# A change to a kernel

A Trainium2 kernel in raw Bass. Each change is traced through the code before it is run; then its result is given, and at the end why.

## The inputs

From the reference program:

~~~python
kernel_name = 'mk_seq_postln_d1_jaxref_r8_4b2c8f'
~~~

The reference program's inputs, by name, type and shape:

~~~text
L0_attn_hidden: float32 [4, 1024, 128]
L0_attn_norm1_w: float32 [128]
L0_attn_norm2_w: float32 [128]
L0_attn_g_wq: float32 [128, 128]
L0_attn_g_kv_down: float32 [128, 32]
L0_attn_g_k_up: float32 [32, 32]
L0_attn_g_v_up: float32 [32, 32]
L0_attn_g_wo: float32 [128, 128]
L0_attn_l_wq: float32 [128, 128]
L0_attn_l_wk: float32 [128, 32]
L0_attn_l_wv: float32 [128, 32]
L0_attn_l_wo: float32 [128, 128]
L0_ffn_sg_w: float32 [256, 128]
L0_ffn_su_w: float32 [256, 128]
L0_ffn_sd_w: float32 [128, 256]
L0_ffn_router_w: float32 [8, 128]
L0_ffn_routing_bias: float32 [8]
L0_ffn_wg: float32 [8, 256, 128]
L0_ffn_wu: float32 [8, 256, 128]
L0_ffn_wd: float32 [8, 128, 256]
~~~

## The kernel

This version passes the check below. Parts that the changes do not touch are left out, as marked.

~~~python
from contextlib import ExitStack
import concourse.bass as bass
from concourse import mybir
F32 = mybir.dt.float32
U32 = mybir.dt.uint32
F16 = mybir.dt.float16
ALU = mybir.AluOpType
ACT = mybir.ActivationFunctionType
AX = mybir.AxisListType
P = 128
D = 128
HEADS, GROUPS, HD = 16, 4, 8
REP = HEADS // GROUPS
B, S = 4, 1024
TPB = S // P
TILES = B * TPB
WINDOW = 32
CT = 4
CN = CT * P
CHUNKS = TILES // CT
QK = (HEADS + GROUPS) * HD
KV = GROUPS * HD
PROJ = QK + KV
VW = 32
EXPERTS, FF = 8, 256
UNITS = (1 + EXPERTS) * FF // P
WEIGHTS = 2 * FF + FF // P * D
EXPERT_LOADS, LOCAL_LOADS = 5, 5
RMS_EPS, LN_EPS = 1e-6, 1e-5
BANK = 512
# ... lines 31 to 33 left out
SLOT_COLS = 2 * BANK
RING_SLOTS, PROB_SLOTS = 2, 6
SIDES = 2
LAG, SHUT_LAG, BAND_LAG, MASK_AT = 2, 4, 4, 2
KEYS = 32
BLOCKS_OF_KEYS = S // KEYS
GAIN = 2.0 ** 11
PARTS = 2
QUARTERS = PARTS * PARTS
TURNED = REP + 1
# ... lines 44 to 46 left out
VALUE_BATCHES, QUERY_BATCHES = 3, 3
SHARES = 3
FINAL = SHARES - 1
SHARE_CHUNKS = (4, 2, 2)
SHARE_TILES = tuple(CT * n for n in SHARE_CHUNKS)
TILES_SO_FAR = tuple(sum(SHARE_TILES[:n + 1]) for n in range(SHARES))
SHARE_FIRST = (0,) + TILES_SO_FAR[:-1]
# ... lines 54 to 61 left out
LATE = CHUNKS - 1
TO_ROW, FIRST_EXPERT, GAIN, WEIGHT = range(D, D + 4)
ROW = D + 4
# ... lines 65 to 109 left out
class Steps:
    def __init__(self, engine, steps, semaphore, value):
        self.engine, self.steps, self.semaphore, self.value = engine, steps, semaphore, value
    def __call__(self, name, instruction, *operands):
        before = self.value(nth(self.steps, name) - 1)
        if not isinstance(before, int) or before:
            self.engine.wait_ge(self.semaphore, before)
        instruction(*operands).then_inc(self.semaphore, 1)
def picked(part, name):
    return nth(P_DVE[part], name)
# ... lines 120 to 125 left out
    v["scan"] = [sb(f"scan{p}", [P, SCAN + most, EXPERTS]) for p in range(2)]
# ... lines 127 to 132 left out
def choose(dve, st, v, part, p_dve, ranked, stage):
    step = Steps(dve, P_DVE[part], p_dve, lambda n: n)
# ... lines 135 to 139 left out
    prob, is_, place, pick1, others, pick2, picks, slot = (
        v[n][:, 0:tiles, :] for n in ("prob", "is_", "place", "pick1", "others", "pick2", "picks", "slot"))
    top1, first, top2, total, slot1, slot2 = (
        v[n][:, 0:tiles] for n in ("top1", "first", "top2", "total", "slot1", "slot2"))
    scan, ends, rank = v["scan"], v["ends"], st["rank"]
# ... lines 145 to 147 left out
    expert, block, start, jump, taken = v["expert"][:, of_stage], v["block"][:, 0:positions], v["start"], v["jump"], v["taken"]
# ... lines 149 to 178 left out
        step("totals", dve.tensor_copy, scan[0][:, SCAN:SCAN + tiles, :], ranked[1])
# ... lines 180 to 190 left out
        step("slot1", dve.tensor_reduce, slot1, is_, AX.X, ALU.add)
# ... lines 192 to 233 left out
        step("expert", dve.tensor_reduce, expert, owners, AX.X, ALU.add)
        step("weights_at", dve.tensor_scalar, expert, expert, float(EXPERTS - 1), 1.0, ALU.min, ALU.add)
# ... lines 236 to 247 left out
        step("gain", dve.tensor_tensor, top1, top1, top2, ALU.subtract)
        step("weight1", dve.tensor_tensor, marked[:, of_part, GAIN], top1, total, ALU.mult)
def slot_order():
    order, step, local = [], 0, iter((1, b, qt) for b in range(B) for qt in range(TPB))
# ... lines 252 to 274 left out
def attention_layers(nc, st):
    x, ident, ident_half, band, select = (st[k] for k in ("x", "ident", "ident_half", "band", "select"))
# ... lines 277 to 282 left out
    for n, (tile, kt, pair, step) in enumerate(order):
# ... lines 284 to 300 left out
    slots = [(position[tile], kt, pair) for tile, kt, pair, _ in order]
# ... lines 302 to 325 left out
    before = {}
    for q in sorted(range(QTILES), key=first_weighed.get):
        before[q] = next((p for p in sorted(range(QTILES), key=first_weighed.get, reverse=True)
                          if bank_of[p] == bank_of[q] and first_weighed[p] < first_weighed[q]), None)
# ... lines 330 to 382 left out
    with ExitStack() as ctx:
        def sb(name, shape, dt=F32):
            return ctx.enter_context(nc.sbuf_tensor(name, shape, dt))
        def ps(name, shape, dt=F32):
            return ctx.enter_context(nc.psum_tensor(name, shape, dt))
        def sem(name):
            return ctx.enter_context(nc.semaphore(name))
# ... lines 390 to 392 left out
        prob = sb("prob", [P, PROB_SLOTS * SLOT_COLS])
# ... lines 394 to 400 left out
        def scores_at(n, at_col, width):
            first = n % RING_SLOTS * SLOT_COLS + at_col
            return ps_s[:, first:first + width]
        def probs_at(n, at_col, width):
            first = n % PROB_SLOTS * SLOT_COLS + at_col
# ... lines 406 to 425 left out
        pairs = sb("pairs", [P, CT, TURNED, GROUPS, QUARTERS, HD], F16)
        r_in, r_tokens = (sb(n, [P, CT, D]) for n in ("r_in", "r_tokens"))
        r_stats, r_moments, r_rstd = sb("r_stats", [P, CT, 6]), sb("r_moments", [P, CT, 2]), sb("r_rstd", [P, CT])
        choice, half = st["choice"], st["half"]
# ... lines 430 to 444 left out
        p_dve, p_exped, p_ranked = (st[n] for n in ("p_dve", "p_exped", "p_ranked"))
# ... lines 446 to 449 left out
        def after(engine, semaphore, value):
            if value > 0:
                engine.wait_ge(semaphore, value)
# ... lines 453 to 485 left out
        def _(sp):
            for b in range(1, B):
                of = slice(b * TPB, (b + 1) * TPB)
                sp.dma_start(x[:, of, :], st["hidden_tiles"][:, of, :]).then_inc(st["x_loaded"][b], 16)
# ... lines 490 to 495 left out
            for e in range(EXPERTS):
                sp.wait_ge(scored, CLEAR_ROWS_EVERY * (e + 1))
                sp.dma_start(x_blocks[e * CAPACITY:(e + 1) * CAPACITY, :],
                             blank[e:e + 1, :].to_broadcast([CAPACITY, P * ROW])).then_inc(rows_cleared, 16)
            sp.dma_start(x_blocks[EXPERTS * CAPACITY:X_BLOCKS, :], blank[EXPERTS:2 * EXPERTS, :]).then_inc(rows_cleared, 16)
            for k, chunk in enumerate(ROUTED):
                after(sp, r_dve, route_value(k - 1, "sum"))
                sp.dma_start(r_in[:], st["hidden_tiles"][:, tiles_of(chunk), :]).then_inc(r_loaded, 16)
            sp.wait_ge(rows_cleared, 16 * ROWS_CLEARED)
        @block.gpsimd
        def _(pool):
            newest, sent = [], [0]
            def issued(semaphore, value):
                newest[:] = [(semaphore, value)]
# ... lines 510 to 519 left out
            def scale(chunk, k):
                pool.wait_ge(summed, SUM * (k + 1))
                after(pool, xt_turned, k)
                pool.tensor_tensor(xn[:], x[:, tiles_of(chunk), :], rstd[:].unsqueeze(2).to_broadcast([P, CT, D]),
                                   ALU.mult).then_inc(xn_ready, 1)
                issued(xn_ready, k + 1)
            def add(chunk, k):
                pool.wait_ge(rope, rope_value(k, 1, "sine_odd"))
                after(pool, norm, norm_value(k - 1, "normed"))
                pool.tensor_tensor(roped[:], roped[:], tsin[:], ALU.add).then_inc(roped_ready, 1)
                issued(roped_ready, k + 1)
            def square_heads(chunk, k):
                pool.wait_ge(roped_ready, k + 1)
                after(pool, split, SPLITS * k)
                pool.tensor_tensor(sqh[:], roped[:], roped[:], ALU.mult).then_inc(head_squared, 1)
                issued(head_squared, k + 1)
            def pair_parts(chunk, k):
                pool.wait_ge(split, SPLITS * (k + 1))
                for i in range(PARTS):
                    pool.tensor_copy(pairs[:, :, REP, :, PARTS + i, :], pairs[:, :, REP, :, 1 - i, :]
                                     ).then_inc(paired, 1)
                to_heads = pairs[:, :, 0:REP].rearrange("p t s g i d -> p t (s g) (i d)")
                pool.tensor_copy(to_heads[:, :, :, PARTS * HD:], to_heads[:, :, :, 0:PARTS * HD]).then_inc(paired, 1)
                issued(paired, PAIRINGS * (k + 1))
            def spread_keys(chunk, k):
                _, b, c = chunk
                pool.wait_ge(parts_out, turn_value(k, TURNS - 1))
# ... lines 547 to 553 stand in the diff
                    pool.tensor_copy(kd[b % 2][rows, blocks, rows],
                                     k_rows[rows, :].rearrange("p (m n) -> p m n", n=KEYS)
                                     ).then_inc(keys_out, 1)
                pool.wait_ge(keys_out, GROUPS * (local_number[chunk] + 1))
            def clear_values(b):
                pool.memset(st["va"][b][:], 0.0).then_inc(values_cleared, 1)
                pool.wait_ge(values_cleared, 2 * b - 1)
                pool.memset(st["va"][b][:, :, :, HD:HD + 1], 1.0).then_inc(values_cleared, 1)
            def make_band():
# ... lines 563 to 565 left out
                for n in range(2):
                    for g in range(GROUPS):
                        rows = half_band[g * KEYS:(g + 1) * KEYS, :]
                        pool.affine_select(out=rows, in_=rows, compare_op=ALU.is_ge, fill=0.0,
# ... lines 570 to 572 left out
                def repeat(to, at_col, of, n, width):
                    pool.tensor_copy(to[:, at_col:at_col + n * width].rearrange("p (n w) -> p n w", w=width),
                                     of.unsqueeze(1).to_broadcast([P, n, width])).then_inc(band_made, 1)
# ... lines 576 to 597 left out
            def make_route():
# ... lines 599 to 601 left out
                for p in range(2):
                    pool.memset(choice["scan"][p][:], 0.0).then_inc(route_made, 1)
                    pool.memset(choice["ends"][p][:], 0.0).then_inc(route_made, 1)
                pool.wait_ge(st["experts_loaded"], 16 * EXPERT_LOADS)
                pool.memset(choice["taken"][:], 0.0).then_inc(route_made, 1)
                pool.tensor_copy(st["marked"][:, :, TO_ROW], st["ids"][:]).then_inc(route_made, 1)
                pool.tensor_copy(choice["base"][:], st["first_slots"]).then_inc(route_made, 1)
# ... lines 609 to 616 left out
            def send(chunk, k, i):
                part = chosen_after[k]
                if i == 0:
                    pool.wait_ge(rows_cleared, 16 * ROWS_CLEARED)
                    pool.wait_ge(route_made, ROUTE_MADE)
                    pool.wait_ge(p_dve[part], picked(part, "index2"))
                    pool.wait_ge(r_dve, route_value(k, TOKEN))
# ... lines 624 to 631 stand in the diff
                if s in CLEAR_VALUES_AT:
                    clear_values(CLEAR_VALUES_AT[s])
                if s == BAND_AT:
                    make_band()
                if s in CLEAR_BLOCKS_AT:
# ... lines 637 to 643 left out
        def _(act):
            def invert(chunk, k):
                act.wait_ge(summed, SUM * k + 2)
                after(act, xn_ready, k)
# ... lines 648 to 655 left out
            def attend(s):
# ... lines 657 to 662 left out
                act.activation(probs_at(n, 0, SLOT_COLS), scores_at(n, 0, SLOT_COLS), ACT.Exp,
                               scale=HD ** -0.5 / GAIN ** 2).then_inc(exped, 1)
# ... lines 665 to 676 left out
        def _(dve):
            def refine(value, of, spare, semaphore, done, gain=1.0):
# ... lines 679 to 682 left out
                for n, (instruction, *operands) in enumerate(steps):
                    if n:
                        dve.wait_ge(semaphore, done + n)
                    instruction(*operands).then_inc(semaphore, 1)
            def sum_squares(chunk, k):
# ... lines 688 to 690 left out
                dve.tensor_scalar(mean[:], mean[:], 1.0 / D, RMS_EPS, ALU.mult, ALU.add).then_inc(summed, 1)
# ... lines 692 to 694 left out
            def move_tokens(chunk, k):
                if chunk[0] and not local_number[chunk]:
                    dve.wait_ge(st["local_loaded"], 16 * LOCAL_LOADS)
                dve.wait_ge(xt_turned, k + 1)
                after(dve, projected, 2 * k)
                dve.tensor_scalar(xt[:], side_tokens(chunk), st["norm_w"][chunk[0]][:], None, ALU.mult
                                  ).then_inc(xt_ready, 1)
            def rotate(chunk, k, h):
# ... lines 703 to 713 left out
                dve.tensor_tensor(roped[:, cols].rearrange("p (t h d) -> p t h d", t=2, d=HD),
                                  pq.rearrange("p t (h d) -> p t h d", d=HD), cs, ALU.mult).then_inc(rope, 1)
                out = tsin[:, cols].rearrange("p (t h i two) -> p t h i two", t=2, i=HD // 2, two=2)
                sn = sin[:, tile:tile + 2, :].rearrange("p t (i two) -> p t i two", two=2)
                for to in range(2):
                    dve.tensor_tensor(out[:, :, :, :, to], half[:, :, :, :, 1 - to],
                                      sn[:, :, :, to].unsqueeze(2).to_broadcast([P, 2, QK // HD, HD // 2]),
                                      ALU.mult).then_inc(rope, 1)
# ... lines 722 to 732 left out
            def move_values(chunk, k):
# ... lines 734 to 740 left out
                for g in range(GROUPS):
                    rows = slice(g * KEYS, (g + 1) * KEYS)
                    dve.tensor_copy(blocks[rows, :, :, g * VW:g * VW + HD],
                                    side_values(chunk)[rows, :, :, g * HD:(g + 1) * HD]).then_inc(values_out, 1)
            def sum_heads(chunk, k):
# ... lines 746 to 748 left out
                dve.tensor_scalar(hs[:], hs[:], 1.0 / HD, RMS_EPS, ALU.mult, ALU.add).then_inc(norm, 1)
            def normalise(chunk, k):
# ... lines 751 to 753 left out
                dve.tensor_tensor(heads(sqh[:]), heads(roped[:]),
                                  hi[:].unsqueeze(2).to_broadcast([P, CT * QK // HD, HD]),
                                  ALU.mult).then_inc(norm, 1)
# ... lines 757 to 763 left out
            def move_parts(chunk, k, j):
# ... lines 765 to 774 left out
                first = c * CN + j * 2 * P
                dve.tensor_copy(qs[b % QUERY_BATCHES][:, :, first:first + 2 * P], side_parts(chunk, j)).then_inc(parts_out, 1)
# ... lines 777 to 781 left out
            def heads_of(q):
# ... lines 783 to 786 left out
                dve.tensor_tensor(on[:].rearrange("p b r d -> p r b d"), sums[:, :, :, 0:HD],
                                  rden[:].unsqueeze(3).to_broadcast([P, REP, P // VW, HD]),
                                  ALU.mult).then_inc(heads_ready, 1)
# ... lines 790 to 814 left out
            def route_add(chunk, k):
# ... lines 816 to 818 left out
                of = x[:, tiles_of(chunk), :]
# ... lines 820 to 827 left out
            def route_token(chunk, k):
                dve.wait_ge(r_powered, k + 1)
                for t in range(CT):
                    of = x[:, tiles_of(chunk).start + t, :]
                    route_step(k)(f"token{t}", dve.tensor_scalar, of, of, r_moments[:, t, 0:1], r_rstd[:, t:t + 1],
                                  ALU.subtract, ALU.mult)
            def route_bias(chunk, k):
# ... lines 835 to 838 left out
                first = k * CT - SHARE_FIRST[part]
# ... lines 840 to 856 left out
        def _(pe):
            side_free = [None] * SIDES
            def take_side(bank, semaphore, value):
                if side_free[bank]:
                    pe.wait_ge(*side_free[bank])
                side_free[bank] = (semaphore, value)
            def turn_tokens(chunk, k):
                pe.wait_ge(xn_ready, k + 1)
                take_side(bank_for[chunk, "turn_tokens"], xt_ready, k + 1)
                for t in range(CT):
                    last = pe.transpose(side_tokens(chunk)[:, t * P:(t + 1) * P], xn[:, t, :], ident[:])
                last.then_inc(xt_turned, 1)
            def project_tokens(chunk, k, h):
# ... lines 870 to 873 left out
                for t in range(2):
                    at_col = (2 * h + t) * P
                    last = pe.matmul(side_projected(chunk, h)[:, t, 0:PROJ], xt[:, at_col:at_col + P],
                                     st["wall"][chunk[0]][:], start=True, stop=True)
                last.then_inc(projected, 1)
            def turn_values(chunk, k):
# ... lines 880 to 883 left out
                for b in range(4):
                    last = pe.matmul(side_values(chunk)[:, b], select[:, b].rearrange("p g n -> p (g n)"), v_rows[:],
                                     start=True, stop=True)
                last.then_inc(values_turned, 1)
            def turn_parts(chunk, k, j):
                pe.wait_ge(paired, PAIRINGS * (k + 1))
                take_side(bank_for[chunk, "turn_parts", j], parts_out, turn_value(k, j))
                if j == TURNS - 1:
                    for t in range(CT):
                        last = pe.transpose(side_keys(chunk)[:, t * P:(t + 1) * P],
                                            pairs[:, t, REP].rearrange("p g i d -> p (g i d)"), ident_half[:])
                else:
                    for t in range(2):
                        for r in range(REP):
                            last = pe.transpose(side_parts(chunk, j)[:, r, t * P:(t + 1) * P],
                                                pairs[:, 2 * j + t, r].rearrange("p g i d -> p (g i d)"), ident_half[:])
                last.then_inc(turned, 1)
            def route_turn(chunk, k):
                pe.wait_ge(r_dve, route_value(k, TOKEN))
                take_side(bank_for[chunk, "route_turn"], r_moved, k + 1)
                for t in range(CT):
                    last = pe.transpose(side_route(chunk)[:, t * P:(t + 1) * P], x[:, tiles_of(chunk).start + t, :], ident[:])
                last.then_inc(r_turned, 1)
            def route_logits(chunk, k):
# ... lines 908 to 911 left out
                for t in range(CT):
                    last = pe.matmul(side_logits(chunk)[:, t, :], r_tokens[:, t, :], st["w_router"][:], start=True, stop=True)
                last.then_inc(r_logits, 1)
            def choose_rank(chunk, k):
# ... lines 916 to 918 left out
                pe.wait_ge(p_dve[part], picked(part, "picks"))
# ... lines 920 to 922 left out
            def score(n):
# ... lines 924 to 931 left out
                if layer:
                    blocks = key_blocks(qt)
                    for m, (kb, at_query, width, at_col) in enumerate(blocks):
                        first = qt * P + at_query
                        last = pe.matmul(scores_at(n, at_col, REP * width).rearrange("p (r q) -> p r q", r=REP),
                                         kd[b % 2][:, kb, :], qs[b % QUERY_BATCHES][:, :, first:first + width], start=True,
                                         stop=True)
                    last.then_inc(scored, 1)
                    return
                for j in range(2):
                    g = 2 * pair + j
                    rows = slice(g * KEYS, (g + 1) * KEYS)
                    last = pe.matmul(scores_at(n, j * BANK, BANK).rearrange("p (r q) -> p r q", r=REP),
                                     ks[b % QUERY_BATCHES][rows, kt * P:(kt + 1) * P], qs[b % QUERY_BATCHES][rows, :, qt * P:(qt + 1) * P],
                                     start=True, stop=True)
                last.then_inc(scored, 1)
            def weigh(w):
# ... lines 949 to 965 left out
                if layer:
                    blocks = key_blocks(qt)
                    for m, (kb, at_query, width, at_col) in enumerate(blocks):
                        last = pe.matmul(bank[:, :, at_query:at_query + width], vd[b % 2][:, kb, :],
                                         probs_at(n, at_col, REP * width).rearrange("p (r q) -> p r q", r=REP),
                                         start=m == 0, stop=m == len(blocks) - 1)
                    last.then_inc(weighed, 1)
                    return
                for g in range(GROUPS):
                    last = pe.matmul(bank[g * VW:(g + 1) * VW, :, :], va[b % VALUE_BATCHES][:, kt, g, :],
                                     probs_at(n + g // 2, g % 2 * BANK, BANK).rearrange("p (r q) -> p r q", q=P),
                                     start=w == firsts[q], stop=w == lasts[q])
                last.then_inc(weighed, 1)
# ... lines 979 to 987 left out
                for w in weigh_at.get(s, []):
                    weigh(w)
            at_every_step(attend, {"turn_tokens": turn_tokens, "project": project_tokens, "turn_values": turn_values,
                                   "turn_parts": turn_parts, "route_turn": route_turn, "route_logits": route_logits,
                                   "choose_rank": choose_rank})
# ... lines 993 to 1014 stand in the diff
    x, ident, weights, choice = (st[k] for k in ("x", "ident", "weights", "choice"))
    index, table, x_rows, dispatched = (st[k] for k in ("index", "table", "x_rows", "dispatched"))
    late = slice(LATE * CT, CHUNKS * CT)
    MARKS = ["is_first", "to_row", "gain", "weight"]
    END = (["first", "second"] + [f"stats{t}" for t in range(CT)]
# ... lines 1020 to 1022 left out
    with ExitStack() as ctx:
        def sb(name, shape, dt=F32):
            return ctx.enter_context(nc.sbuf_tensor(name, shape, dt))
        def ps(name, shape, dt=F32):
            return ctx.enter_context(nc.psum_tensor(name, shape, dt))
        def sem(name):
            return ctx.enter_context(nc.semaphore(name))
        x_in = sb("x_in", [P, CT, D])
# ... lines 1031 to 1044 stand in the diff
        moments = [sb(f"moments{f}", [P, CT, 2]) for f in range(CHUNKS + 1)]
        rstd = [sb(f"rstd{f}", [P, CT]) for f in range(CHUNKS + 1)]
        shift = [sb(f"shift{f}", [P, CT]) for f in range(CHUNKS)]
        y_rows = nc.dram_tensor("y_rows", [2 * TILES * P + 2 * EXPERTS * P, D], F32).ap()
        ps_gu = [ps(f"ps_gu{p}", [P, 2, 2 * FF]) for p in range(2)]
        ps_h = ps("ps_h", [P, 2, 2, P])
        ps_y = ps("ps_y", [P, 2, D])
        ps_x = ps("ps_x", [P, CT, P])
        ps_r = ps("ps_r", [P, 3, SHARE_TILES[FINAL], EXPERTS])
        x_loaded, l_dve, l_rstd, l_turned, l_moved, l_logits = (
            sem(n) for n in ("x_loaded", "l_dve", "l_rstd", "l_turned", "l_moved", "l_logits"))
        p_dve, p_exped, p_ranked = (st[n] for n in ("p_dve", "p_exped", "p_ranked"))
        rows_loaded = [sem(f"rows_loaded{p}") for p in range(RING)]
        marks_read = sem("marks_read")
# ... lines 1059 to 1061 left out
        gates, silus, hiddens, h_turned, h_moved, downs, y_out = (
            sem(n) for n in ("gates", "silus", "hiddens", "h_turned", "h_moved", "downs", "y_out"))
# ... lines 1064 to 1068 left out
        def after(engine, semaphore, value):
            if value > 0:
                engine.wait_ge(semaphore, value)
        def part_of(m):
            return sum(m >= end for end in SHARE_PAIRS)
# ... lines 1074 to 1077 left out
        def routed(n):
            return SEQUENCE[n][0] == "routed"
        def routed_before(n):
            return sum(kind == "routed" for kind, _ in SEQUENCE[:max(n, 0)])
        def gate(n):
            return ps_gu[n % 2][:, :, 0:FF] if routed(n) else ps_gu[n % 2][:, 0].rearrange("p (t f) -> p t f", f=FF)
        def up(n):
            return ps_gu[n % 2][:, :, FF:] if routed(n) else ps_gu[n % 2][:, 1].rearrange("p (t f) -> p t f", f=FF)
        def turned_at(step):
            return [c for c, when in TURN_AT.items() if when == step]
        TURNED = sorted(TURN_AT, key=TURN_AT.get)
        block = ctx.enter_context(nc.Block())
        @block.sync
        def _(sp):
            sp.dma_start(x_in[:], st["hidden_tiles"][:, late, :]).then_inc(x_loaded, 16)
            def load_chosen(half):
                sp.wait_ge(y_sent[half], 16 * 2 * (PAIRS - EARLY_PAIRS if half else EARLY_PAIRS))
                for f in range(SHARE_CHUNKS[0], CHUNKS) if half else range(SHARE_CHUNKS[0]):
                    of = y_rows[2 * f * CN:2 * (f + 1) * CN, :].rearrange("(t p k) d -> p t k d", p=P, k=2)
                    sp.dma_start(chosen_y[f][:], of).then_inc(chosen[f], 16)
            row_at = [sp.alloc_register(f"row{k}") for k in range(2 * GROUP)]
            for m in range(PAIRS):
                if m % GROUP == 0:
# ... lines 1101 to 1111 stand in the diff
            load_chosen(1)
            for p in range(2):
                sp.wait_ge(out_stored[p], 16 * CHUNKS // 2)
        @block.gpsimd
        def _(pool):
# ... lines 1117 to 1119 left out
            def dispatch(part):
                pool.wait_ge(p_dve[part], picked(part, "index2"))
                if part == FINAL:
                    pool.wait_ge(l_dve, nth(LATE_STEPS, f"token{CT - 1}"))
                for t in range(SHARE_FIRST[part], TILES_SO_FAR[part]):
# ... lines 1125 to 1131 stand in the diff
                    pool.indirect_dma_start(
                        y_rows, bass.IndirectOffsetOnAxis(ap=to_row[:, m, t:t + 1], axis=0), y[m][:, t, :], None
                    ).then_inc(y_sent[half_of(m)], 16)
            def power(f):
                pool.wait_ge(f_dve[f], nth(END, "var_eps"))
                pool.tensor_tensor(rstd[f][:], rstd[f][:], st["half"][:], ALU.pow).then_inc(f_rstd, 1)
            late_power()
            for m in range(PAIRS):
                if m in BEFORE_SEND:
                    dispatch(BEFORE_SEND[m])
# ... lines 1142 to 1145 left out
        def _(act):
            def silu(n):
                act.wait_ge(gates, n + 1)
                after(act, hiddens, n - 1)
                act.activation(gated[n % 2][:], gate(n), ACT.Silu).then_inc(silus, 1)
            def move_rows(m):
                act.wait_ge(rows_turned, m + 1)
                after(act, gates, ROUTED_AT[m] - 1)
                act.activation(rows_t[m % 2][:], ps_x[:, 0:2, :], ACT.Copy).then_inc(rows_moved, 1)
            def move_tokens(c):
                act.wait_ge(tokens_turned, TURNED.index(c) + 1)
                act.activation(tokens_t[:, chunk(c), :], ps_x[:], ACT.Copy).then_inc(tokens_moved, 1)
            def move_hidden(n):
                act.wait_ge(h_turned, SEQUENCE[n][1] + 1)
                after(act, downs, n - 1)
# ... lines 1161 to 1163 left out
                act.dma_start(out.rearrange("b (t p) d -> p (b t) d", p=P)[:, chunk(f), :], result[f % 2][:]
                              ).then_inc(out_stored[f % 2], 16)
            def normed(f):
                act.wait_ge(f_dve[f], nth(END, "shift"))
                after(act, out_stored[f % 2], 16 * (f // 2))
# ... lines 1169 to 1175 stand in the diff
                    if step + 1 < len(SEQUENCE) and routed(step + 1):
                        move_rows(SEQUENCE[step + 1][1])
                if 0 <= step - 1 < len(SEQUENCE) and routed(step - 1):
                    move_hidden(step - 1)
                for c in turned_at(step):
                    move_tokens(c)
                if step == LATE_AT + 2:
                    act.wait_ge(l_dve, nth(LATE_STEPS, "logit"))
                    act.activation(choice["logits"][FINAL][:], choice["logits"][FINAL][:], ACT.Exp, scale=-1.0).then_inc(p_exped[FINAL], 1)
# ... lines 1185 to 1188 left out
        def _(dve):
            def late_step():
                return Steps(dve, LATE_STEPS, l_dve, lambda n: n)
            def end_step(f):
                return Steps(dve, END, f_dve[f], lambda n: n)
# ... lines 1194 to 1196 left out
            def norm(step, of, n):
                each(step, "stats", dve.bn_stats, lambda t: stats[n][:, t, :], lambda t: of[:, t, :])
                each(step, "moments", dve.bn_aggr, lambda t: moments[n][:, t, :], lambda t: stats[n][:, t, :])
                step("var_eps", dve.tensor_scalar, rstd[n][:], moments[n][:, :, 1], LN_EPS, None, ALU.add)
            def scale(step, name, to, of, n):
                each(step, name, dve.tensor_scalar, lambda t: to[:, t, :], lambda t: of[:, t, :],
                     lambda t: moments[n][:, t, 0:1], lambda t: rstd[n][:, t:t + 1], ALU.subtract, ALU.mult)
            def multiply(n):
                dve.wait_ge(silus, n + 1)
                if routed(n):
                    after(dve, h_turned, routed_before(n - 1))
                    to = hidden[n % 2][:]
                else:
                    after(dve, downs, n - 1)
                    to = hidden_t[n % 2][:].rearrange("p f t n -> p f (t n)")
                dve.tensor_tensor(to, up(n), gated[n % 2][:], ALU.mult).then_inc(hiddens, 1)
            def move_y(n):
# ... lines 1214 to 1223 stand in the diff
                    dve.wait_ge(f_dve[c], nth(END, "second"))
# ... lines 1225 to 1242 stand in the diff
                shared = [SHARED_AT[2 * f + k] for k in range(2)]
                before = [s for s in shared if s + LAST <= n]
                assert len(before) in (0, 2), (f, n, shared)
                after(dve, y_out, max(before, default=-1) + 1)
                step("first", dve.tensor_tensor, acc[:, chunk(f), :], (acc if before else x)[:, chunk(f), :],
                     chosen_y[f][:, :, 0, :], ALU.add)
# ... lines 1249 to 1257 stand in the diff
                    dve.wait_ge(x_loaded, 16)
                    late_step()("sum", dve.tensor_tensor, x[:, late, :], x[:, late, :], x_in[:], ALU.add)
                    norm(late_step(), x[:, late, :], CHUNKS)
                if n == LATE_AT - 1:
                    dve.wait_ge(l_rstd, 1)
                    scale(late_step(), "token", x[:, late, :], x[:, late, :], CHUNKS)
                if n == LATE_AT + 1:
                    dve.wait_ge(l_logits, 1)
                    late_step()("logit", dve.tensor_tensor, choice["logits"][FINAL][:, SHARE_TILES[FINAL] - CT:, :],
                                ps_r[:, 0, 0:CT, :], st["bias"][:].unsqueeze(1).to_broadcast([P, CT, EXPERTS]), ALU.add)
                for part, stage in [(part, stage) for part, at in PICK_AT.items() for stage, when in at.items() if when == n]:
                    if stage == "prob":
                        dve.wait_ge(p_exped[part], 1)
                    if stage == "totals":
                        dve.wait_ge(p_ranked[part], 1)
                    choose(dve, st, choice, part, p_dve[part], [ps_r[:, 1 + k] for k in range(2)], stage)
                for f in [f for f, when in GATHERED_AT.items() if when == n]:
                    combine(f, n)
                for f in [f for f, when in END_AT.items() if when == n]:
                    dve.wait_ge(y_out, SHARED_AT[2 * f + 1] + 1)
# ... lines 1278 to 1283 left out
        def _(pe):
            ahead = [[pe.alloc_register(f"ahead{s}_{k}") for k in range(2 * GROUP)] for s in range(2)]
            weights_at, side_moved = {}, {}
            def side_free():
                for semaphore, value in side_moved.values():
                    pe.wait_ge(semaphore, value)
            def load_weights(m):
                if m in SHARE_PAIRS:
                    pe.wait_ge(p_dve[part_of(m)], picked(part_of(m), "table"))
                of = ahead[m // GROUP % 2]
                pe.load(of, table[0:1, 2 * m:2 * (m + GROUP)])
                for k in range(GROUP):
                    weights_at[m + k] = [pe.snap(r, min_val=0, max_val=EXPERTS * WEIGHTS) for r in of[2 * k:2 * k + 2]]
            def gate_up(n):
# ... lines 1298 to 1302 left out
                after(pe, hiddens, n - 1)
                if kind == "routed":
                    for t, e in enumerate(weights_at[m]):
                        last = pe.matmul(ps_gu[n % 2][:, t, :], rows_t[m % 2][:, t, :], weights[:, bass.ds(e, 2 * FF)],
                                         start=True, stop=True)
                else:
                    for f in range(2 * FF // P):
                        last = pe.matmul(ps_gu[n % 2][:, f // 2, f % 2 * 2 * P:(f % 2 + 1) * 2 * P],
                                         weights[:, f * P:(f + 1) * P], tokens_t[:, 2 * m:2 * m + 2, :], start=True, stop=True)
                last.then_inc(gates, 1)
            def turn_hidden(n):
                pe.wait_ge(hiddens, n + 1)
                after(pe, h_moved, SEQUENCE[n][1])
                for t in range(2):
                    for f in range(2):
                        last = pe.transpose(ps_h[:, f, t, :], hidden[n % 2][:, t, f * P:(f + 1) * P], ident[:])
                last.then_inc(h_turned, 1)
            def turn_rows(m):
                pe.wait_ge(rows_loaded[m % RING], 32 * (m // RING + 1))
# ... lines 1322 to 1328 stand in the diff
                side_moved["tokens"] = (tokens_moved, TURNED.index(c) + 1)
                for t in range(CT):
                    last = pe.transpose(ps_x[:, t, :], x[:, c * CT + t, :], ident[:])
                last.then_inc(tokens_turned, 1)
            def down(n):
                kind, m = SEQUENCE[n]
                if kind == "routed":
# ... lines 1336 to 1338 left out
                after(pe, y_out, n)
                for t in range(2):
                    for f in range(2):
                        at_col = 2 * FF + f * D
                        of = weights[:, bass.ds(weights_at[m][t] + at_col, D)] if kind == "routed" else \
# ... lines 1344 to 1351 stand in the diff
                    picks = choice["picks"][:, 0:SHARE_TILES[part], :]
                    pe.matmul(ps_r[:, 1], st["earlier"][:], picks, start=True, stop=True)
                    pe.matmul(ps_r[:, 2], st["ones"][:], picks, start=True, stop=True).then_inc(p_ranked[part], 1)
                if n < len(SEQUENCE):
                    gate_up(n)
                    if n + 1 < len(SEQUENCE) and routed(n + 1):
                        turn_rows(SEQUENCE[n + 1][1])
                if 0 <= n - 1 < len(SEQUENCE) and routed(n - 1):
                    turn_hidden(n - 1)
                if 0 <= n - LAST < len(SEQUENCE):
                    down(n - LAST)
                if n == LATE_AT + 1:
                    pe.wait_ge(tokens_moved, 1)
                    for t in range(CT):
                        last = pe.matmul(ps_r[:, 0, t, :], tokens_t[:, LATE * CT + t, :], st["w_router"][:], start=True,
                                         stop=True)
                    last.then_inc(l_logits, 1)
                for c in turned_at(n):
                    if c == LATE:
                        pe.wait_ge(l_dve, nth(LATE_STEPS, f"token{CT - 1}"))
                    turn_tokens(c)
                if n + 2 < len(SEQUENCE) and routed(n + 2) and SEQUENCE[n + 2][1] % GROUP == 0:
                    load_weights(SEQUENCE[n + 2][1])
def setup_phase(nc, ins, st):
    with ExitStack() as ctx:
# ... lines 1377 to 1379 left out
        loaded, latent_loaded, made, folded = (
            ctx.enter_context(nc.semaphore(n)) for n in ("loaded", "latent_loaded", "made", "folded"))
        block = ctx.enter_context(nc.Block())
        first = [
# ... lines 1384 to 1389 left out
        second = [
# ... lines 1391 to 1397 left out
        def _(sp):
            sp.dma_start(down_t[:], ins["g_kv_down_t"]).then_inc(latent_loaded, 16)
            sp.dma_start(up[:], ins["g_kv_up"]).then_inc(latent_loaded, 16)
            sp.dma_start(st["x"][:, 0:TPB, :], st["hidden_tiles"][:, 0:TPB, :]).then_inc(st["x_loaded"][0], 16)
            for to, of in second:
                sp.dma_start(to, of).then_inc(st["local_loaded"], 16)
        @block.scalar
        def _(act):
            for to, of in first:
                act.dma_start(to, of).then_inc(loaded, 16)
            act.wait_ge(loaded, 16 * len(first))
# ... lines 1409 to 1424 left out
        def _(dve):
            dve.wait_ge(folded, 1)
            dve.tensor_copy(st["wall"][0][:, D:PROJ], ps_w[:]).then_inc(folded, 1)
            dve.wait_ge(folded, 2)
def program(nc, ins, out):
    with ExitStack() as ctx:
        def sb(name, shape, dt=F32):
            return ctx.enter_context(nc.sbuf_tensor(name, shape, dt))
        st = {
            "marked": sb("marked", [P, TILES, ROW]),
            "ident": sb("ident", [P, P]), "ident_half": sb("ident_half", [P, P], F16),
# ... lines 1436 to 1439 left out
            "wo": [sb(f"wo{n}", [P, D]) for n in range(2)],
# ... lines 1441 to 1444 left out
        st.update(
            weights=sb("weights", [P, (1 + EXPERTS) * WEIGHTS]),
            constants=sb("constants", [P, CONSTANTS]),
            **{n: [ctx.enter_context(nc.semaphore(f"{n}{part}")) for part in range(SHARES)] for n in ("p_dve", "p_exped", "p_ranked")},
            expert_ins=ins, local_loaded=ctx.enter_context(nc.semaphore("local_loaded")), x_loaded=[ctx.enter_context(nc.semaphore(f"x_in_batch{b}")) for b in range(B)],
# ... lines 1450 to 1456 stand in the diff
            hidden_tiles=ins["hidden"].rearrange("b (t p) d -> p (b t) d", p=P))
        names, at = dict(zip(CONSTANT_NAMES, CONSTANT_SIZES)), 0
        views = {}
        for name, size in names.items():
            views[name], at = st["constants"][:, at:at + size], at + size
        st.update(rank=views["rank"], numbers=views["numbers"], regions=views["regions"], first_slots=views["first_slots"],
                  origins=[views["origins"], views["origins_twice"]],
                  multiples=views["multiples"].rearrange("p (e m) -> p e m", e=EXPERTS))
        with ExitStack() as both:
            st.update(
                qs=[both.enter_context(nc.sbuf_tensor(f"qs{b}", [P, REP, S], F16)) for b in range(QUERY_BATCHES)],
                ks=[both.enter_context(nc.sbuf_tensor(f"ks{b}", [P, S], F16)) for b in range(QUERY_BATCHES)],
                kd=[both.enter_context(nc.sbuf_tensor(f"kd{p}", [P, BLOCKS_OF_KEYS, P], F16)) for p in range(2)],
                va=[both.enter_context(nc.sbuf_tensor(f"va{b}", [P, TPB, GROUPS, VW], F32)) for b in range(VALUE_BATCHES)],
                vd=[both.enter_context(nc.sbuf_tensor(f"vd{p}", [P, BLOCKS_OF_KEYS, P], F32)) for p in range(2)])
# ... lines 1472 to 1480 left out
def kernel(**inputs):
# ... lines 1482 to 1492 left out
    rows = np.arange(B * S * 2 + 2 * EXPERTS * P).astype(np.float32)
# ... lines 1494 to 1518 left out
~~~

## The check

Each version is built for the chip and then run in the instruction-level simulator with its race detector on. The run must end, and the outputs must be finite and agree with the reference within bounds. A version can fail by a data race, a semaphore race, a deadlock, NaN or inf, wrong values, a read of memory that it has not written, or a refusal by the build. The simulator fills memory that was never written with NaN and refuses most reads of bytes that still belong to an earlier tile.

## Change 1, to the kernel above

~~~diff
--- before.py
+++ after.py
@@ -547,7 +547,7 @@
                 if b >= 2:
                     pool.wait_ge(weighed, batch_weighed(1, b - 2))
                 pool.wait_ge(*newest[0])
-                after(pool, st["dispatched"], sent[0])
+                after(pool, st["dispatched"][0], sent[0])
                 blocks = slice(c * CN // KEYS, (c + 1) * CN // KEYS)
                 for g in range(GROUPS):
                     rows = slice(g * KEYS, (g + 1) * KEYS)
@@ -624,8 +624,8 @@
                 t, n = SHARE_FIRST[part] + i // 2, i % 2
                 pool.indirect_dma_start(
                     st["x_rows"], bass.IndirectOffsetOnAxis(ap=st["index"][:, t, n:n + 1], axis=0), st["marked"][:, t, :], None
-                ).then_inc(st["dispatched"], 16)
-                sent[0] = 16 * (2 * SHARE_FIRST[part] + i + 1)
+                ).then_inc(st["dispatched"][part], 16)
+                sent[0] = 16 * (i + 1)
             def attend(s):
                 if s in shut_at:
                     shut_later(shut_at[s])
@@ -993,22 +993,25 @@
 PAIRS = POSITIONS // 2
 SHARE_PAIRS = tuple(end // 2 for end in SHARE_ENDS)
 EARLY_PAIRS = -(-EARLY_POSITIONS // 2)
-RING = 4
+RING = 8
 GROUP = 4
-SEQUENCE = [("routed", m) for m in range(PAIRS)] + [("shared", j) for j in range(TILES // 2)]
+FIRST_SHARED = 4
+SEQUENCE = ([("shared", j) for j in range(FIRST_SHARED)] + [("routed", m) for m in range(PAIRS)]
+            + [("shared", j) for j in range(FIRST_SHARED, TILES // 2)])
 ROUTED_AT = {m: n for n, (kind, m) in enumerate(SEQUENCE) if kind == "routed"}
 SHARED_AT = {j: n for n, (kind, j) in enumerate(SEQUENCE) if kind == "shared"}
-LATE_BEGIN, LATE_AT = 1, 3
-PICK_AT = {1: {"prob": 0, "first": 0, "second": 1, "third": 1, "weights": 1, "totals": 2, "scan": 2, "slots": 2, "slot1": 3,
+MARKED_AT = {ROUTED_AT[m] + 2: m // GROUP for m in range(0, PAIRS, GROUP)}
+LATE_BEGIN, LATE_AT = 2, 4
+PICK_AT = {1: {"prob": 0, "first": 0, "second": 1, "third": 1, "weights": 1, "totals": 2, "scan": 2, "slots": 3, "slot1": 3,
                "slot2": 3, "blocks": 4, "ends": 4, "starts": 5, "past": 5, "rows": 6, "experts": 6},
-           2: {"prob": 6, "first": 7, "second": 7, "third": 8, "weights": 8, "totals": 9, "scan": 9, "slots": 10, "slot1": 10,
+           2: {"prob": 7, "first": 7, "second": 8, "third": 8, "weights": 8, "totals": 9, "scan": 9, "slots": 10, "slot1": 10,
                "slot2": 11, "blocks": 12, "ends": 12, "starts": 13, "past": 13, "rows": 14, "experts": 14}}
-TURN_AT = {c: SHARED_AT[c * CT // 2] - 3 for c in range(LATE)} | {LATE: LATE_AT}
-GATHERED_AT = {0: 35, 1: 36, 2: 37, 3: 38, 4: 45, 5: 47, 6: 49, 7: 51}
+TURN_AT = {c: max(SHARED_AT[c * CT // 2] - 3, c - 1) for c in range(LATE)} | {LATE: LATE_AT}
+GATHERED_AT = {0: 40, 1: 40, 2: 41, 3: 43, 4: 47, 5: 47, 6: 49, 7: 51}
 END_AT = {f: max(SHARED_AT[2 * f + 1] + 2, GATHERED_AT[f]) for f in range(CHUNKS)}
 END_STEPS = 2
-FINALS_AFTER = 33
-BEFORE_SEND = {2: 1, 9: 2}
+FINALS_AFTER = PAIRS - 1
+BEFORE_SEND = {0: 1, 2: 2}
 LAST = 2
 STEPS = range(0, len(SEQUENCE) + 7)
 def expert_phase(nc, ins, out, st):
@@ -1031,14 +1034,14 @@
         choice["past"] = sb("past", [P, SHARE_POSITIONS[FINAL] * LISTS[FINAL]])
         tokens_t = sb("tokens_t", [P, TILES, P])
         acc = sb("acc", [P, TILES, D])
-        rows = [sb(f"rows{p}", [P, 2, ROW]) for p in range(RING)]
+        rows = sb("rows", [P, RING, 2, ROW])
         rows_t = [sb(f"rows_t{p}", [P, 2, P]) for p in range(2)]
         gated = [sb(f"gated{p}", [P, 2, FF]) for p in range(2)]
         hidden = [sb(f"hidden{p}", [P, 2, FF]) for p in range(2)]
         hidden_t = [sb(f"hidden_t{p}", [P, 2, 2, P]) for p in range(2)]
         y = [sb(f"y{m}", [P, 2, D]) for m in range(PAIRS)]
         to_row, of_weight = sb("to_row", [P, PAIRS, 2], U32), sb("of_weight", [P, PAIRS, 2])
-        is_first = sb("is_first", [P, 2])
+        is_first = sb("is_first", [P, GROUP, 2])
         chosen_y = [sb(f"chosen_y{f}", [P, CT, 2, D]) for f in range(CHUNKS)]
         result = [sb(f"result{p}", [P, CT, D]) for p in range(2)]
         stats = [sb(f"stats{f}", [P, CT, 6]) for f in range(CHUNKS + 1)]
@@ -1101,11 +1104,12 @@
                     after(sp, p_dve[part_of(m)], picked(part_of(m), "row"))
                     sp.load(row_at, st["row_table"][0:1, 2 * m:2 * (m + GROUP)])
                     first_rows = [sp.snap(r, min_val=0, max_val=(X_BLOCKS - 1) * P) for r in row_at]
-                sp.wait_ge(dispatched, 16 * 2 * TILES_SO_FAR[part_of(m)])
+                if m == 0 or m in SHARE_PAIRS:
+                    sp.wait_ge(dispatched[part_of(m)], 16 * 2 * SHARE_TILES[part_of(m)])
                 after(sp, rows_turned, m - RING + 1)
-                after(sp, marks_read, len(MARKS) * (m - RING + 1))
+                after(sp, marks_read, len(MARKS) * ((m - RING) // GROUP + 1))
                 for t in range(2):
-                    sp.dma_start(rows[m % RING][:, t, :], x_rows[bass.ds(first_rows[2 * (m % GROUP) + t], P), :]
+                    sp.dma_start(rows[:, m % RING, t, :], x_rows[bass.ds(first_rows[2 * (m % GROUP) + t], P), :]
                                  ).then_inc(rows_loaded[m % RING], 16)
                 if m == FINALS_AFTER:
                     load_chosen(0)
@@ -1125,7 +1129,7 @@
                     for k in range(2):
                         pool.indirect_dma_start(
                             x_rows, bass.IndirectOffsetOnAxis(ap=index[:, t, k:k + 1], axis=0), st["marked"][:, t, :], None
-                        ).then_inc(dispatched, 16)
+                        ).then_inc(dispatched[part], 16)
             def send_y(m):
                 pool.wait_ge(y_out, ROUTED_AT[m] + 1)
                 for t in range(2):
@@ -1169,7 +1173,8 @@
                 for t in range(CT):
                     act.activation(result[f % 2][:, t, :], acc[:, f * CT + t, :], ACT.Identity, bias=shift[f][:, t:t + 1],
                                    scale=rstd[f][:, t:t + 1]).then_inc(f_result, 1)
-            move_rows(0)
+            for c in turned_at(-1):
+                move_tokens(c)
             for step in STEPS:
                 if step < len(SEQUENCE):
                     silu(step)
@@ -1214,10 +1219,9 @@
                 dve.wait_ge(downs, n + 1)
                 kind, m = SEQUENCE[n]
                 if kind == "routed":
-                    dve.wait_ge(marks_read, len(MARKS) * (m + 1))
-                    for t in range(2):
-                        last = dve.tensor_scalar(y[m][:, t, :], ps_y[:, t, :], of_weight[:, m, t:t + 1], None, ALU.mult)
-                    last.then_inc(y_out, 1)
+                    dve.wait_ge(marks_read, len(MARKS) * (m // GROUP + 1))
+                    dve.tensor_tensor(y[m][:], ps_y[:], of_weight[:, m, :].unsqueeze(2).to_broadcast([P, 2, D]), ALU.mult
+                                      ).then_inc(y_out, 1)
                     return
                 c = m * 2 // CT
                 if GATHERED_AT[c] < n + LAST:
@@ -1225,18 +1229,21 @@
                 base = acc if GATHERED_AT[c] < n + LAST else x
                 pair = slice(2 * m, 2 * m + 2)
                 dve.tensor_tensor(acc[:, pair, :], base[:, pair, :], ps_y[:], ALU.add).then_inc(y_out, 1)
-            def read_marks(m):
-                step = Steps(dve, MARKS, marks_read, lambda n: m * len(MARKS) + n)
-                dve.wait_ge(rows_loaded[m % RING], 32 * (m // RING + 1))
-                if m in SHARE_PAIRS:
-                    dve.wait_ge(p_dve[part_of(m)], picked(part_of(m), "weights_at"))
-                of = rows[m % RING]
-                step("is_first", dve.tensor_tensor, is_first[:], of[:, :, FIRST_EXPERT],
-                     choice["expert"][:, 2 * m:2 * m + 2], ALU.is_equal)
-                step("to_row", dve.scalar_tensor_tensor, to_row[:, m, :], is_first[:], -1.0, of[:, :, TO_ROW], ALU.mult,
+            def read_marks(g):
+                pairs = slice(g * GROUP, (g + 1) * GROUP)
+                step = Steps(dve, MARKS, marks_read, lambda n: g * len(MARKS) + n)
+                for m in range(g * GROUP, (g + 1) * GROUP):
+                    dve.wait_ge(rows_loaded[m % RING], 32 * (m // RING + 1))
+                if g * GROUP in SHARE_PAIRS:
+                    part = part_of(g * GROUP)
+                    dve.wait_ge(p_dve[part], picked(part, "weights_at"))
+                of = rows[:, g * GROUP % RING:g * GROUP % RING + GROUP, :, :]
+                step("is_first", dve.tensor_tensor, is_first[:], of[:, :, :, FIRST_EXPERT],
+                     choice["expert"][:, 2 * g * GROUP:2 * (g + 1) * GROUP].rearrange("p (m t) -> p m t", t=2), ALU.is_equal)
+                step("to_row", dve.scalar_tensor_tensor, to_row[:, pairs, :], is_first[:], -1.0, of[:, :, :, TO_ROW], ALU.mult,
                      ALU.add)
-                step("gain", dve.tensor_tensor, is_first[:], is_first[:], of[:, :, GAIN], ALU.mult)
-                step("weight", dve.tensor_tensor, of_weight[:, m, :], is_first[:], of[:, :, WEIGHT], ALU.add)
+                step("gain", dve.tensor_tensor, is_first[:], is_first[:], of[:, :, :, GAIN], ALU.mult)
+                step("weight", dve.tensor_tensor, of_weight[:, pairs, :], is_first[:], of[:, :, :, WEIGHT], ALU.add)
             def combine(f, n):
                 step = end_step(f)
                 dve.wait_ge(chosen[f], 16)
@@ -1249,9 +1256,9 @@
                 step("second", dve.tensor_tensor, acc[:, chunk(f), :], acc[:, chunk(f), :], chosen_y[f][:, :, 1, :], ALU.add)
             for n in STEPS:
                 if n < len(SEQUENCE):
-                    if routed(n):
-                        read_marks(SEQUENCE[n][1])
                     multiply(n)
+                if n in MARKED_AT:
+                    read_marks(MARKED_AT[n])
                 if 0 <= n - LAST < len(SEQUENCE):
                     move_y(n - LAST)
                 if n == LATE_BEGIN:
@@ -1322,7 +1329,7 @@
                 side_free()
                 side_moved["rows"] = (rows_moved, m + 1)
                 for t in range(2):
-                    last = pe.transpose(ps_x[:, t, :], rows[m % RING][:, t, 0:D], ident[:])
+                    last = pe.transpose(ps_x[:, t, :], rows[:, m % RING, t, 0:D], ident[:])
                 last.then_inc(rows_turned, 1)
             def turn_tokens(c):
                 side_free()
@@ -1344,8 +1351,8 @@
                             weights[:, at_col:at_col + D]
                         last = pe.matmul(ps_y[:, t, :], hidden_t[n % 2][:, f, t, :], of, start=f == 0, stop=f == 1)
                 last.then_inc(downs, 1)
-            load_weights(0)
-            turn_rows(0)
+            for c in turned_at(-1):
+                turn_tokens(c)
             for n in STEPS:
                 for part in [part for part, at in PICK_AT.items() if at["weights"] + 1 == n]:
                     pe.wait_ge(p_dve[part], picked(part, "picks"))
@@ -1450,7 +1457,7 @@
             choice=choice_tiles(sb), half=sb("half", [P, CT]),
             x=st["marked"][:, :, 0:D], ids=sb("ids", [P, TILES]), index=sb("index", [P, TILES, 2], U32),
             table=sb("table", [P, POSITIONS], U32), row_table=sb("row_table", [P, POSITIONS], U32), earlier=sb("earlier", [P, P]), ones=sb("ones", [P, P]),
-            dispatched=ctx.enter_context(nc.semaphore("dispatched")),
+            dispatched=[ctx.enter_context(nc.semaphore(f"dispatched{part}")) for part in range(SHARES)],
             x_rows=nc.dram_tensor("x_rows", [X_BLOCKS * P, ROW], F32).ap(),
             w_router=sb("w_router", [P, EXPERTS]), bias=sb("bias", [P, EXPERTS]),
             experts_loaded=ctx.enter_context(nc.semaphore("experts_loaded")),
~~~

### Trace

1. Hunks in order.
 - Attention: `dispatched[0]` is waited, `dispatched[part]` is incremented, `sent[0] = 16*(i+1)`.
 - Schedule: `RING` becomes 8; four shared entries precede the routed ones; `MARKED_AT`, `LATE_*`, `PICK_AT`, `TURN_AT`, `GATHERED_AT`, `FINALS_AFTER`, `BEFORE_SEND` change.
 - Buffers: `rows` becomes one tensor [P,8,2,132], `is_first` [P,4,2].
 - SP: `dispatched` is waited once per share, `marks_read` by group.
 - Pool: per-share increment.
 - ACT and PE prologues: chunk 0 tokens in place of row 0.
 - DVE: `move_y` as one `tensor_tensor`; `read_marks` per four pairs, after `multiply`.
 - Program: three `dispatched` semaphores.

2. Sizes. `PAIRS` is defined from left-out lines. The old table has `GATHERED_AT[4..7] = 45,47,49,51`, which equals `SHARED_AT[2f+1]` for 36 pairs, and the new 41, 43, 49, 51 fit `PAIRS + j` too. This is inference, not proof. With 36, routed pairs occupy n=4..39 and shared j≥4 sits at 36+j. With 44, the last y would move at step 49 and chunk 4 would be awaited at 47, a deadlock; that is the main residual risk.

3. Row ring. Load m waits `rows_turned >= m-7` and `4*((m-8)//4+1)`. m=0 gives -4 and m=4 gives 0, both skipped; m=8 gives 4 (group 0 read); m=11 gives 4; m=35 gives 28 (groups 0..6, and slot 3's previous user 27 is in group 6). Both readers of a slot have finished before it is refilled. They also passed their `rows_loaded[m % RING]` waits, so the counts 32, 64 are unambiguous.

4. Does grouped marking block itself? `read_marks(g)` runs at step 4g+6 and needs row 4g+3, whose load needs `rows_turned >= 4g-4` and groups up to g-2. Both are earlier. `move_y(4)` runs at step 6, after `read_marks(0)` in the same trip, and waits 4. The last group, 8, is at step 38, before `move_y(36)`. Closed. `is_first` reuse starts with a wait for `marks_read >= 4g`, so it is ordered. Shapes are [P,4,2] everywhere. A group cannot straddle shares if share ends are multiples of 4, which the old `load_weights` (called on `% GROUP == 0`, testing `m in SHARE_PAIRS`) already needed.

5. Dispatch. For share 0, SP waits 16*2*16=512 at m=0, and attention sends i=0..31. Shares 1 and 2 wait 256 each on their own semaphore. SP is in order, so earlier shares stay covered. Pool dispatches share 1 before `send_y(0)`, waiting `index2`; the slots of share 1 finish at step 3. It dispatches share 2 before `send_y(2)`, with slots at step 11. DVE uses a separate `y[m]` per pair and waits for `chosen` only from step 40, so a stalled Pool does not stop step 11. Scatter against loads of earlier shares was unordered before as well; the destination rows come from left-out lines.

6. PE token order. `TURN_AT` gives chunk 0: max(-3,-1)=-1; chunk 1: 0; LATE: 4; chunk 2: 37; chunk 3: 39. `TURNED` is 0,1,7,2,... PE at n=5 still has `pe.wait_ge(tokens_moved, 1)` before reading `tokens_t[:, LATE*CT+t, :]`. Chunk 0 meets that value, and LATE needs 3. Is this a race? At n=4 `turn_tokens(LATE)` sets `side_moved["tokens"] = (tokens_moved, 3)`. At n=5 `routed(6)` is true, so `turn_rows(2)` runs before the logits matmul and its `side_free()` waits `tokens_moved >= 3`. The stale wait is redundant; the suspicion closes on `side_free`.

7. Late chain. DVE: sum at step 2, token at 3. PE turns at n=4, ACT moves at 4, PE logits at n=5, DVE logit at 5, ACT Exp at 6, `prob` of part 2 at 7. No cycle: DVE step 3 needs only gates 4 and downs 2, both issued by PE n=3.

8. PSUM bank of `ps_r`: 3*8*8*4=768 bytes, one bank. Part 1 `slots` now runs at step 3 and may read ranked values. PE writes `ps_r[:, 0]` at n=5, after `turn_hidden(4)` waited `hiddens >= 5`, incremented at DVE step 4. VectorE is strict FIFO in the Trainium skill's account of queues, and `slot1` waits on the preceding step, so the read is finished. Part 1 ranks: PE n=2, totals at DVE 2. Part 2: weights 8, PE 9, totals 9. Closed.

9. Shared-to-routed transition. `multiply(2)` writes `hidden_t[0]`, read by `down(2)`. ACT `move_hidden(4)` waits `downs >= 3`. `multiply(6)` waits `h_turned >= routed_before(5) = 1`, covering `hidden[0]` of n=4. `move_rows(0)` runs at ACT step 3, after `turn_rows(0)` at PE n=3. `load_weights(0)` runs at n=2, before `gate_up(4)`. Group 2 overwrites the first registers at n=10; the last use, `down(7)`, is at 9. Token waits inside `gate_up` are left out; shared weights are in the same `weights` tensor that routed pairs read at once before.

10. Accumulation. Chunks 0 and 1 gather at 40 with shared entries 0..3 done: `before` has 2, `acc` is the base, and `move_y` used x (40<2 is false). Chunk 2 at 41: shared 40,41 give 42>41, so 0. Chunk 3 at 43: 44>43, 0. Chunk 4 at 47: 46 and 47, so 2, and `move_y(45)` used x since 47<47 is false. Chunk 5: 48>47, 0. Chunks 6 and 7: 0. The assertion holds throughout, and every base agrees.

11. `load_chosen(0)`. SP waits for all early sends after m=35. The old SP did so before loading m=34, whose transpose PE needed at n=33, so early pairs are few enough (at most about 32). Early y then moves by about step 37, before 40. The other half's last y moves at 41 and is needed at 47. Closed.

12. `move_y` operands: one PSUM input, `of_weight` broadcast from SBUF, output in SBUF. The skill's PSUM page allows VectorE one PSUM tensor input, so this is legal. Pool reads `to_row` after `y_out`, which follows the DVE's own marks wait.

13. Space: `rows` grows by 4*2*132*4=4224 bytes, `is_first` by 24. The total cannot be formed; the printed large buffers come to roughly 176,000 bytes, with small ones unseen, under about 208 KiB. PSUM is unchanged at eight banks.

14. Weighing: no fault is found. The riskiest access is the logits matmul's read of LATE tokens behind the stale wait for 1, closed by `side_free()` in `turn_rows(2)`. The remaining doubts are the pair count and the left-out lines. The forecast is a pass.

Verdict before the run: it passes the check (chance of passing: 77 in 100).

### Result

The version passed the check.

## Why change 1 passed

A near version failed with a semaphore race:

~~~text
SemaphoreRace: Pool (I-7740) increments semaphore 114:dispatched from 768 to 784 and is not ordered after SP (I-7257)'s wait for it >= 768, which can be met by Pool (I-7676) (incremented it to 528), Pool (I-7679) (incremented it to 544), Pool (I-7682) (incremented it to 560), Pool (I-7685) (incremented it to 576), Pool (I-7688) (incremented it to 592), Pool (I-7691) (incremented it to 608), Pool (I-7694) (incremented it to 624), Pool (I-7697) (incremented it to 640), Pool (I-7700) (incremented it to 656), Pool (I-7703) (incremented it to 672), Pool (I-7706) (incremented it to 688), Pool (I-7709) (incremented it to 704), Pool (I-7712) (incremented it to 720), Pool (I-7715) (incremented it to  [cut]
~~~

From that version to this one:

~~~diff
--- before.py
+++ after.py
@@ -548,5 +548,5 @@
                     pool.wait_ge(weighed, batch_weighed(1, b - 2))
                 pool.wait_ge(*newest[0])
-                after(pool, st["dispatched"], sent[0])
+                after(pool, st["dispatched"][0], sent[0])
                 blocks = slice(c * CN // KEYS, (c + 1) * CN // KEYS)
                 for g in range(GROUPS):
@@ -625,6 +625,6 @@
                 pool.indirect_dma_start(
                     st["x_rows"], bass.IndirectOffsetOnAxis(ap=st["index"][:, t, n:n + 1], axis=0), st["marked"][:, t, :], None
-                ).then_inc(st["dispatched"], 16)
-                sent[0] = 16 * (2 * SHARE_FIRST[part] + i + 1)
+                ).then_inc(st["dispatched"][part], 16)
+                sent[0] = 16 * (i + 1)
             def attend(s):
                 if s in shut_at:
@@ -1105,5 +1105,6 @@
                     sp.load(row_at, st["row_table"][0:1, 2 * m:2 * (m + GROUP)])
                     first_rows = [sp.snap(r, min_val=0, max_val=(X_BLOCKS - 1) * P) for r in row_at]
-                sp.wait_ge(dispatched, 16 * 2 * TILES_SO_FAR[part_of(m)])
+                if m == 0 or m in SHARE_PAIRS:
+                    sp.wait_ge(dispatched[part_of(m)], 16 * 2 * SHARE_TILES[part_of(m)])
                 after(sp, rows_turned, m - RING + 1)
                 after(sp, marks_read, len(MARKS) * ((m - RING) // GROUP + 1))
@@ -1129,5 +1130,5 @@
                         pool.indirect_dma_start(
                             x_rows, bass.IndirectOffsetOnAxis(ap=index[:, t, k:k + 1], axis=0), st["marked"][:, t, :], None
-                        ).then_inc(dispatched, 16)
+                        ).then_inc(dispatched[part], 16)
             def send_y(m):
                 pool.wait_ge(y_out, ROUTED_AT[m] + 1)
@@ -1457,5 +1458,5 @@
             x=st["marked"][:, :, 0:D], ids=sb("ids", [P, TILES]), index=sb("index", [P, TILES, 2], U32),
             table=sb("table", [P, POSITIONS], U32), row_table=sb("row_table", [P, POSITIONS], U32), earlier=sb("earlier", [P, P]), ones=sb("ones", [P, P]),
-            dispatched=ctx.enter_context(nc.semaphore("dispatched")),
+            dispatched=[ctx.enter_context(nc.semaphore(f"dispatched{part}")) for part in range(SHARES)],
             x_rows=nc.dram_tensor("x_rows", [X_BLOCKS * P, ROW], F32).ap(),
             w_router=sb("w_router", [P, EXPERTS]), bias=sb("bias", [P, EXPERTS]),
~~~

The easiest place to break was the `dispatched` count. `BEFORE_SEND = {0: 1, 2: 2}` lets Pool start share 2 before `send_y(2)`, behind the y wait of pair 1 and the waits of `dispatch` itself on `p_dve[part]` and `l_dve`. By the message, none of these orders it after SP's wait for share 1.

In the near version all shares used one semaphore. SP waited for `16 * 2 * TILES_SO_FAR[part_of(m)]`, which is 16*2*24 = 768 for share 1. The message names Pool taking `dispatched` from 768 to 784, not ordered after SP's wait for 768. Shares 0 and 1 make 48 increments of 16, which is 768, so that increment is the first scatter of share 2. The rule, from the message: an increment beyond a waited value must be ordered after that wait or after the increments that the wait counted.

This version gives each share its own semaphore, through `.then_inc(dispatched[part], 16)`. SP waits once per share for `16 * 2 * SHARE_TILES[part_of(m)]`: 512, 256 and 256. Each value is that share's full total, so no later increment of that semaphore exists, and another share's increments cannot meet the wait. SP runs its shares in order, so the single waits still cover later pairs.

In the kernel before the change, `BEFORE_SEND = {2: 1, 9: 2}` put share 2 behind the y wait of pair 8. What ordered it after SP's first wait for 768 was the wait of `dispatch` itself on `p_dve[part]`: `index2` of share 2 came at DVE step 11, behind `move_y(9)`, and `down(9)` followed `turn_rows(12)`, whose row SP loads only after that wait.

On a chip. No chip run of this version is shown, and a pass in the simulator leaves that open.

The trace in hindsight. The forecast was right. Step 5 examined the deciding lines and recounted 512 and 256 correctly, but it never said why a separate semaphore matters: each wait equals its semaphore's final total, while dispatch now runs ahead of SP. Step 14 instead ranked the logits read behind `side_free()` as riskiest; that closure is sound.

Step 7 is false in "DVE step 3 needs only gates 4 and downs 2": `multiply(3)` waits `silus` 4, and `LATE_AT - 1` = 3 adds `dve.wait_ge(l_rstd, 1)`.

Guesses or left-out lines carried the 36 pairs in step 2, "attention sends i=0..31" and the `index2` timing in step 5, "about 32" early pairs in step 11, and the space total in step 13. The pass settles that the build fits and that the schedule ends under the simulator, not each guessed number.

To carry over. When a change moves the producers of a shared counting semaphore earlier, check that every increment beyond a waited value is ordered after that wait or after the increments that the wait counted, or that the wait is for the semaphore's final total.
